# A change to a kernel

A Trainium2 kernel in raw Bass. Each change is traced through the code before it is run; then its result is given, and at the end why.

## The inputs

From the reference program:

~~~python
kernel_name = 'mk_gnn_resnorm_d4_gnn_r8_66adf8'
~~~

The reference program's inputs, by name, type and shape:

~~~text
x: float32 [6250, 64]
src: int32 [206250]
dst: int32 [206250]
edge_attr_16: float32 [206250, 16]
edge_attr_64: float32 [206250, 64]
edge_weight: float32 [206250]
L0_gnn_emb_ea: float32 [16, 64]
L0_gnn_Wl0: float32 [64, 64]
L0_gnn_bl0: float32 [64]
L0_gnn_Wr0: float32 [64, 64]
L0_gnn_Wl1: float32 [64, 64]
L0_gnn_bl1: float32 [64]
L0_gnn_Wr1: float32 [64, 64]
L0_gnn_Wl2: float32 [64, 64]
L0_gnn_bl2: float32 [64]
L0_gnn_Wr2: float32 [64, 64]
L1_gnn_W1_0: float32 [64, 64]
L1_gnn_W2_0: float32 [64, 64]
L1_gnn_W1_1: float32 [64, 64]
L1_gnn_W2_1: float32 [64, 64]
L3_gnn_W1: float32 [64, 64]
L3_gnn_as1: float32 [8, 8]
L3_gnn_ad1: float32 [8, 8]
L3_gnn_b1: float32 [64]
L3_gnn_W2: float32 [64, 64]
L3_gnn_as2: float32 [8, 8]
L3_gnn_ad2: float32 [8, 8]
L3_gnn_b2: float32 [64]
L3_gnn_W3: float32 [64, 64]
L3_gnn_as3: float32 [8, 8]
L3_gnn_ad3: float32 [8, 8]
L3_gnn_b3: float32 [64]
~~~

## The kernel

This version passes the check below. Parts that the changes do not touch are left out, as marked.

~~~python
import itertools
import numpy as np
import concourse.bass as bass
from concourse import mybir
from concourse.alu_op_type import AluOpType as ALU
from contextlib import ExitStack
F32 = mybir.dt.float32
B16 = mybir.dt.bfloat16
I32 = mybir.dt.int32
ACT = mybir.ActivationFunctionType
AX = mybir.AxisListType.X
N, E, D, EA, H, C = 6250, 206250, 64, 16, 8, 8
P = 128
G = 7
GE = G * P
NG = -(-E // GE)
# ... lines 17 to 19 left out
NP = NCH * CH
TC = CH // P
WIN = 32
SUB = P // H
NSUB = WIN // SUB
R = 3
RR = 6
ROW = D + H
BIG = float(2 ** 50)
EPS = 1e-5
SLOPE = 0.2
PARTS = 3
PART = NG // PARTS
TS = NP // P
GB = 4
SL = 112
MW = 120
NBK = 46
PC = 4
NPC = TS // PC
PW = D + 4
# ... lines 41 to 50 stand in the diff
SAGE_BLOCKS = 43
PAIRS = NBK // 2
NOTE = 2
SLW = P
LISTED = NG - GB * SAGE_BLOCKS
GC = 13
NGC = TS // GC
assert TS == PC * NPC and TS == GC * NGC and NG == PARTS * PART and 2 * NG <= 512
# ... lines 59 to 65 stand in the diff
def bc(ap, shape, axis):
    return ap.unsqueeze(axis).broadcast_to(shape)
class Sem:
    def __init__(self, handle):
        self.handle, self.base = handle, 0
    def at(self, count):
        return self.base + count
    def done(self, total):
        self.base += total
def due(count):
    return not isinstance(count, int) or count > 0
class Chain:
    def __init__(self, engine, sem):
        self.engine, self.sem, self.n, self.offset, self.per = engine, sem, 0, 0, 0
# ... lines 80 to 83 left out
    def mark(self, ins):
        self.n += 1
        ins.then_inc(self.sem.handle, 1)
    def join(self):
        self.engine.wait_ge(self.sem.handle, self.sem.at(self.offset + self.n))
    def close(self):
        n, self.n = self.n, 0
        return n
def build(nc, A, out):
    ctx = ExitStack()
    with ctx:
        def sb(name, shape, dt=F32):
            return ctx.enter_context(nc.sbuf_tensor(name, shape, dt))
        def sem(name):
            return Sem(ctx.enter_context(nc.semaphore(name)))
        def dram(name, shape, dt=F32):
            return nc.dram_tensor(name, shape, dt, kind="Internal").ap()
        node_table = dram("node_table", (NP, D))
        gat_table = dram("gat_table", (NP, ROW))
# ... lines 103 to 108 stand in the diff
        xT = sb("xT", [P, NP])
        X = sb("X", [P, NP // P, D])
# ... lines 111 to 115 left out
        widest = sb("widest", [P, 1])
        bad = sb("bad", [P, 2])
        bad16 = sb("bad16", [P, 1], B16)
# ... lines 119 to 121 left out
        widest_i = sb("widest_i", [1, 1], I32)
        shift = sb("shift", [P, 1])
        base_col = sb("base_col", [P, 1])
        far_rel = sb("far_rel", [P, G])
        ident = sb("ident", [P, P])
# ... lines 127 to 132 stand in the diff
        iota = counts[:, 0:WIN]
        part = sb("part", [P, 1])
# ... lines 135 to 137 left out
        pick = sb("pick", [P, SUB])
        heads = sb("heads", [P, H])
        widen = sb("widen", [H, ROW])
# ... lines 141 to 156 left out
        work = sb("work", [P, 3 * R * GE])
# ... lines 158 to 162 left out
        rep = sb("rep", [P, G, P])
# ... lines 164 to 182 left out
        def lay(region, sizes):
# ... lines 184 to 187 left out
            assert at <= region.shape[1]
            return rings
# ... lines 190 to 195 stand in the diff
        Y_parts = [in_parts(x) for x in parts_later]
        X_parts = [in_parts(x) for x in [X[:].rearrange("p t d -> p (t d)")[:, 0:TS * D // 2], X[:].rearrange("p t d -> p (t d)")[:, TS * D // 2:],
                                         work[:, 3 * R * GE - TS * D // 2:]]]
# ... lines 199 to 203 left out
        pay, aux_sel, meta, rem3, noted = lay(scratch[:], [(GB, G * PW), (2, G * WIN), (2, GB * G * (PW - D)), (3, GB * G), (2, TS * NOTE)])
# ... lines 205 to 213 left out
        hot = sb("hot", [P, GB * G, TS], B16)
# ... lines 215 to 221 left out
        GT = GB * G
        both = spare_y[:, 0:GT * (TS + GT)].rearrange("p (j n) -> p j n", n=TS + GT)
        same, sooner = [spare_y[:, GT * (TS + GT) + i * GT * GT // 2:GT * (TS + GT) + (i + 1) * GT * GT // 2].bitcast(B16
                        ).rearrange("p (j n) -> p j n", n=GT) for i in range(2)]
# ... lines 226 to 232 left out
        at = lay_cols + 2 * G * H
# ... lines 234 to 249 left out
        bank = {i: ctx.enter_context(nc.psum_tensor(f"bank{i}", [P, 512], F32)) for i in [4, 5, 6, 7]}
        bank[0], bank[1], bank[2], bank[3] = scores2[:, 0:512], scores2[:, 512:1024], scores[:, 0:512], scores[:, 512:1024]
        s_load = sem("inputs_loaded")
        s_x = sem("nodes_loaded")
        s_ve = sem("vector_chain")
# ... lines 255 to 261 left out
        s_sources = sem("sources_listed")
# ... lines 263 to 265 left out
        s_attr = [sem(f"attributes_loaded{i}") for i in range(RR)]
        s_attr_bin = [sem(f"binned_attributes_loaded{i}") for i in range(GB)]
        s_attr64 = [sem(f"wide_attributes_loaded{i}") for i in range(R)]
        s_ids = [sem(f"sources_loaded{i}") for i in range(2)]
        s_blank = [sem(f"bins_blanked{i}") for i in range(2)]
        s_binned = [sem(f"edges_binned{i}") for i in range(GB)]
        s_pays = [sem(f"cells_or_one_hots_loaded{i}") for i in range(RR)]
        s_kept = [sem(f"adjacency_kept{i}") for i in range(R)]
# ... lines 274 to 284 stand in the diff
                 "once", "prod_ready", "mean_ready", "cleared", "nodes_ready", "tile_ready", "x_ready", "act_ready", "kept",
# ... lines 286 to 294 stand in the diff
        loads += [(pair[k][h * D:(h + 1) * D, :], A[n]) for k in pairs for h, n in enumerate(pairs[k])]
        loads += [(attend[k][:, 0:D], A["G" + k]) for k in "132"]
        assert PARTS <= TC
# ... lines 298 to 300 left out
        with nc.Block() as block:
            @block.sync
            def _(sp):
                sp.dma_start(Y[:], A["x"].rearrange("(p t) d -> p t d", t=TS)).then_inc(s_x.handle, 16)
                sp.dma_start(group_dst.rearrange("p (h e) -> p h e", h=PARTS),
                             A["dst_rows"].rearrange("(h p) e -> p h e", p=PART)).then_inc(s_load.handle, 16)
                sp.dma_start(dst_i, A["dst"]).then_inc(s_load.handle, 16)
                sp.dma_start(later_i, A["dst"][LAYERS:P, :]).then_inc(s_load.handle, 16)
                for o, i in loads:
                    sp.dma_start(o, i).then_inc(s_load.handle, 16)
            @block.gpsimd
            def _(po):
                link = Chain(po, q["nodes_split"])
                high, middle, low = X_parts
                po.wait_ge(s_x.handle, 16)
                link(nc.gpsimd.tensor_copy(high, Y[:]))
                link(nc.gpsimd.tensor_tensor(Y[:], Y[:], high, ALU.subtract))
                link(nc.gpsimd.tensor_copy(middle, Y[:]))
                link(nc.gpsimd.tensor_tensor(low, Y[:], middle, ALU.subtract))
            @block.vector
            def _(ve):
# ... lines 322 to 327 stand in the diff
                    src = group_dst[:, h * GE:(h + 1) * GE]
                    link.mark(nc.vector.tensor_reduce(ends[:, 0, h:h + 1], src, AX, ALU.min))
# ... lines 330 to 337 left out
                link.mark(nc.vector.memset(ones16[:], 1.0))
                link.mark(nc.vector.memset(maxrank[:], 0.0))
# ... lines 340 to 345 stand in the diff
                for i in range(RR):
                    link.mark(nc.vector.memset(cells[i], 1.0))
# ... lines 348 to 374 left out
                nc.vector.tensor_scalar(bad16[:], bad[:, 0:1], 1.0, None, ALU.min).then_inc(q["bad_counted"].handle, 1)
# ... lines 376 to 382 left out
                for i, k in enumerate("132"):
                    link(nc.vector.tensor_copy(attend[k][:, D:D + 40], bank[3][0:D, i * 40:(i + 1) * 40]))
# ... lines 385 to 391 stand in the diff
                for i, k in enumerate("132"):
# ... lines 393 to 395 left out
                pe.wait_ge(q["bad_counted"].handle, 1)
                nc.tensor.matmul(bank[4][:, 0:1], ones16[:], bad16[:],
                                 start=True, stop=True).then_inc(q["bad_summed"].handle, 1)
# ... lines 399 to 410 left out
        def slot_total(s, ring, n=NG):
            return n // ring + (s < n % ring)
# ... lines 413 to 481 left out
                def _(po):
                    def group(g, base=0.0):
                        po.wait_ge(f_load.handle, f_load.at((g + 1) * 16 * n_load))
                        po.sem_inc(s_passed.handle, 1)
                        for j in range(G):
                            nc.gpsimd.indirect_dma_start(rows[0][:, j, 0:D], None, table,
                                                         bass.IndirectOffsetOnAxis(idx[:, j:j + 1], 0)
                                                         ).then_inc(f_rows.handle, 16)
                    further(po, group, whole=NG)
# ... lines 491 to 559 left out
                def _(po):
                    def group(g, base=0.0):
                        po.wait_ge(f_load.handle, f_load.at((g + 1) * 32 + 16 * NCH))
                        po.sem_inc(s_passed.handle, 1)
                        for j in range(G):
                            nc.gpsimd.indirect_dma_start(rows[0][:, j, :], None, gat_table,
                                                         bass.IndirectOffsetOnAxis(idx[:, j:j + 1], 0)
                                                         ).then_inc(f_rows.handle, 16)
                    further(po, group, whole=NG)
# ... lines 569 to 702 left out
        def laps(per, u, it, j, ring):
            k = per * u + j
            return k % ring, it * (per * UB // ring) + k // ring
        def wait(engine, *pairs):
            some = [(s, c) for s, c in pairs if due(c)]
            for s, c in some:
                engine.wait_ge(s.handle, s.at(c))
            if any(not isinstance(c, int) for s, c in some):
                engine.sem_inc(s_passed.handle, 1)
        def sage_pass(name, table, nodes, B, spares, first_pass=False):
# ... lines 713 to 731 left out
            pieces = NPC * B
            solid_pieces = NPC * PAIRS if first_pass else 0
            def solid(b):
                return first_pass and b % 2 == 0
            def solid_before(qn):
                b, i = divmod(qn, NPC)
# ... lines 738 to 746 stand in the diff
            sums = [bank[5]] if first_pass else [bank[5], bank[7]]
            JR, SR = len(joint), len(sums)
            HALVES = 1 if first_pass else 2
            def half_sums(u, half):
# ... lines 751 to 757 stand in the diff
            added = []
            for b in range(B):
# ... lines 760 to 778 left out
            with nc.Block() as block:
                @block.sync
                def _(sp):
# ... lines 782 to 794 left out
                    def aux_load(b, u, it, j):
                        g = (GB + 1) * b + j
                        s, lap = laps(GB + 1, u, it, j, R)
# ... lines 798 to 800 left out
                    def near_load(b, u, it, i):
                        qn = NPC * b + i
                        s, lap = laps(NPC, u, it, i, RR)
                        wait(sp, (q["fetched"], qn - RR + 1))
                        sp.dma_start(near_later[s], near_table[ds(b, 1), :, i * PC * SLW:(i + 1) * PC * SLW].rearrange("o p f -> (o p) f")
                                     ).then_inc(s_row[s].handle, 16)
                    def near_keep(b, u, it, i):
                        qn = NPC * b + i
                        s, lap = laps(NPC, u, it, i, R)
# ... lines 810 to 820 stand in the diff
                                if i == 0 and ranked_ahead(b):
                                    source_load(b + RANK_LEAD, u + RANK_LEAD)
# ... lines 823 to 846 left out
                    if first_pass:
# ... lines 848 to 853 stand in the diff
                def _(po):
                    def scatter(b, u):
                        for r in range(GB):
                            m = GB * b + r
                            wait(po, (q["pay_ready"], m + 1), (q["slot_ready"], b + 1),
# ... lines 859 to 884 left out
                def _(pe):
                    def spread_cells(qn, b, u, it, i):
                        s, lap = laps(NPC, u, it, i, RR)
# ... lines 888 to 891 left out
                        last.then_inc(q["spread"].handle, 1)
                    def fetch(qn, b, u, it, i):
                        k = NPC * u + i
                        s, lap = laps(NPC, u, it, i, RR)
                        found = near[k % R] if first_pass else near_later[s]
                        wait(pe, (q["near_ready"], qn + 1) if first_pass else (s_row[s], 16 * lap + 16), (q["joined"], qn - JR + 1))
                        for c in range(PC):
                            for n, part_of in enumerate(nodes):
# ... lines 900 to 909 stand in the diff
                        last.then_inc(q["adj_ready"].handle, 1)
                    def add_cells(b, u, i):
                        qn, k = NPC * b + i, NPC * u + i
                        wait(pe, (q["cells_ready"], qn + 1), (q["far_hot_ready"], qn + 1),
# ... lines 914 to 927 left out
                    def plain_sums(n):
# ... lines 929 to 935 left out
                        last.then_inc(q["sum_ready"].handle, 1)
# ... lines 937 to 942 left out
                    def rank_event(b):
# ... lines 944 to 951 stand in the diff
                        wait(pe, (s_attr_bin[r], 16 * (b + 1)), (q["pay_ready"], m),
                             *([(q["rows_free"], b - LEAD + 1)] if r == 2 else []))
                        nc.tensor.matmul(bank[0][:, 0:G * D], attr_bin[r][0:G * EA, :], emb[:], start=True, stop=True
                                         ).then_inc(q["bin_ea_ready"].handle, 1)
                    def aux_event(b, u, it, j):
                        g = (GB + 1) * b + j
                        s, lap = laps(GB + 1, u, it, j, R)
                        wait(pe, (s_attr64[s], 16 * lap + 16), (q["auxsel_ready"], g + 1), (q["auxacc_done"], g))
# ... lines 960 to 964 left out
                    def body(b, u, it):
                        ahead = after(b, u, it, LEAD)
                        for i in range(NPC):
# ... lines 968 to 983 left out
                            if first_pass and not (begun and i < 2):
# ... lines 985 to 990 stand in the diff
                                    if n == 0 and k == 0 and begun:
# ... lines 992 to 1012 left out
                def _(ve):
                    link = Chain(ve, s_ve)
                    ready_further(ve)
                    def near_cells(qn, b, u, it, i):
                        k = NPC * u + i
                        s, lap = laps(NPC, u, it, i, R)
# ... lines 1019 to 1025 stand in the diff
                        wait(ve, (q["fetched"], qn + 1), (q["cells_summed"], qn - RR + 1))
                        nc.vector.tensor_tensor(cellf[s][0:SL, :, 0:D], joint[k % JR][0:SL, 0:PC * D].rearrange("p (c d) -> p c d", d=D),
                                                payf[s][0:SL, :, 0:D], ALU.add).then_inc(q["joined"].handle, 1)
                    def turned_cells(qn, k, s):
                        qs = solid_before(qn)
                        wait(ve, (q["adj_ready"], qs - R + 1))
                        nc.vector.tensor_tensor(turned[qs % R][0:SL, :].rearrange("p (c m) -> p c m", m=P), bc(counts[0:SL, 1:P + 1], [SL, PC, P], 1),
                                                bc(payf[s][0:SL, :, D], [SL, PC, P], 2), ALU.is_equal).then_inc(q["turned_ready"].handle, 1)
# ... lines 1034 to 1041 left out
                    def plain_add(n):
                        s, lap = n % RR, n // RR
# ... lines 1044 to 1065 left out
                        nc.vector.scalar_tensor_tensor(rem[:, :], quot[:], -float(TS), ids[b % 2][:], ALU.mult, ALU.add).then_inc(q["ids_split"].handle, 1)
# ... lines 1067 to 1069 left out
                    def describe(b):
# ... lines 1071 to 1078 left out
                        nc.vector.memset(of_block[:, :, 3], 0.0).then_inc(q["meta_ready"].handle, 1)
                    def same_bins(b):
                        link.mark(nc.vector.tensor_tensor(same, bc(rem[:, :], [P, GT, GT], 1), bc(rem[:, :], [P, GT, GT], 2), ALU.is_equal))
                    def sooner_in_bins(b):
                        link.join()
# ... lines 1084 to 1090 stand in the diff
                        link(nc.vector.tensor_reduce(ranks[:, :], both, AX, ALU.add))
                        nc.vector.scalar_tensor_tensor(slots[b % RANK_LEAD][:], ranks[:, :], float(TS), remb[:, :], ALU.mult, ALU.add
                                                       ).then_inc(q["slot_ready"].handle, 1)
# ... lines 1094 to 1117 left out
                        nc.vector.tensor_tensor(w, w, aux_sum, ALU.add).then_inc(q["auxacc_done"].handle, 1)
                    def body(b, u, it):
                        ahead = after(b, u, it, LEAD)
                        for i in range(NPC):
                            qn, k = NPC * b + i, NPC * u + i
                            s, lap = laps(NPC, u, it, i, RR)
# ... lines 1124 to 1137 left out
                            if first_pass:
                                if not (isinstance(b, int) and qn + 2 >= pieces):
                                    near_cells(qn + 2, *spot(b, u, it, i, 2))
# ... lines 1141 to 1147 stand in the diff
                    if first_pass:
                        near_cells(0, 0, 0, 0, 0)
# ... lines 1150 to 1162 left out
                def _(ac):
# ... lines 1164 to 1168 left out
                    def weigh(qn, k, s):
                        qs = solid_before(qn)
# ... lines 1171 to 1175 left out
                    def cells_load(b, u, it, i):
                        qn = NPC * b + i
                        s, lap = laps(NPC, u, it, i, RR)
# ... lines 1179 to 1185 left out
                    def rectify(qn, s):
                        wait(ac, (q["joined"], qn + 1))
                        nc.scalar.activation(cellf[s][0:SL, :, 0:D], cellf[s][0:SL, :, 0:D], ACT.Relu).then_inc(q["cells_ready"].handle, 1)
                    def keep(b, u, it, i):
                        qs = solid_before(NPC * b + i)
                        s, lap = qs % R, qs // R
                        wait(ac, (q["adj_ready"], qs + 1), (s_kept[s], 16 * lap))
# ... lines 1193 to 1202 stand in the diff
                            wait(ac, (q["noted"], NPC * (m + 1)))
                            ac.dma_start(notes[ds(m, 1), :, :].rearrange("o p f -> (o p) f"), noted[m % 2][0:SL, :]).then_inc(s_notes[m % 2].handle, 16)
                    def pack(b, u, r):
                        m = GB * b + r
                        wait(ac, (q["bin_ea_ready"], m + 1), (s_binned[r], 16 * G * b), (q["meta_ready"], b + 1))
                        nc.scalar.activation(binf[r][:, :, 0:D], bank[0][:, 0:G * D].rearrange("p (j d) -> p j d", d=D), ACT.Copy)
                        nc.scalar.activation(binf[r][:, :, D:PW], meta[u % 2][:, r * G:(r + 1) * G, :], ACT.Copy).then_inc(q["pay_ready"].handle, 1)
# ... lines 1210 to 1213 left out
                    def body(b, u, it):
# ... lines 1215 to 1217 left out
                        for i in range(NPC):
                            qn, k = NPC * b + i, NPC * u + i
                            s, lap = laps(NPC, u, it, i, RR)
# ... lines 1221 to 1228 left out
                                note(qn, b, i, s)
                            if i > 1 and solid(b):
# ... lines 1231 to 1236 stand in the diff
                        for b in range(LEAD + 1):
                            blank(b, b)
# ... lines 1239 to 1247 left out
                    if first_pass:
                        for i in range(R):
# ... lines 1250 to 1255 stand in the diff
                if not first_pass:
                    s_row[s].done(16 * slot_total(s, RR, pieces))
# ... lines 1258 to 1266 left out
            if first_pass:
                for s in range(R):
                    s_kept[s].done(16 * slot_total(s, R, solid_pieces))
                    s_row_kept[s].done(16 * slot_total(s, R, pieces))
# ... lines 1271 to 1278 stand in the diff
                @block.vector
                def _(ve):
                    link = Chain(ve, s_ve)
                    link(nc.vector.tensor_reduce(bad[:, 0:1], maxrank[:], AX, ALU.max))
                    nc.vector.tensor_scalar(bad16[:], bad[:, 0:1], float(SL), None, ALU.is_ge).then_inc(q["bad_counted"].handle, 1)
                    ve.wait_ge(q["bad_summed"].handle, 2)
                    link(nc.vector.tensor_scalar(bad[:, 1:2], bank[4][:, 0:1], 1.0, float(WIN), ALU.min, ALU.mult))
                    link(nc.vector.tensor_tensor(widest[:], widest[:], bad[:, 1:2], ALU.max))
                    link(nc.vector.tensor_copy(widest_i[:], widest[0:1, :]))
                    s_ve.total = link.close()
                @block.tensor
                def _(pe):
# ... lines 1291 to 1296 stand in the diff
            beside, pieces = n1 - 1, NPC * PAIRS
            begin = [beside * m // PAIRS for m in range(PAIRS + 1)]
# ... lines 1299 to 1351 left out
                def _(po):
                    def gather(n, s, lap):
                        wait(po, (q["msg_ready"], n - RR + 1))
                        for k in range(G):
                            nc.gpsimd.indirect_dma_start(rows[s][:, k, 0:D], None, table,
                                                         bass.IndirectOffsetOnAxis(listed_of(n + g0, k), 0)
                                                         ).then_inc(s_rows[s].handle, 16)
                    for n in range(n1):
                        gather(n, n % RR, n // RR)
# ... lines 1361 to 1646 left out
                def _(po):
                    low(po, *split[1:])
                @block.sync
                def _(sp):
                    for c in range(NCH):
                        store_nodes(sp, c, tiles(c) if last_one else Y[:, c * TC:(c + 1) * TC, :])
# ... lines 1653 to 1677 left out
                def _(ve):
                    for c in range(NCH):
                        ve.wait_ge(q["prod_ready"].handle, q["prod_ready"].at(c + 1))
                        nc.vector.memset(accT[LO, span(c)], 0.0).then_inc(q["cleared"].handle, 1)
                    for c in range(NCH):
                        ve.wait_ge(q["nodes_ready"].handle, q["nodes_ready"].at(c + 1))
                        nc.vector.tensor_copy(Y[:, c * TC:(c + 1) * TC, :], by_tile(turns_out[c % 2])).then_inc(q["tile_ready"].handle, 1)
                        if c:
                            rest(ve, c - 1, *split)
                    rest(ve, NCH - 1, *split)
                @block.gpsimd
                def _(po):
                    low(po, *split[1:])
                @block.tensor
                def _(pe):
                    hidden(pe, "g0")
                    pe.wait_ge(q["act_ready"].handle, q["act_ready"].at(NCH))
                    for c in range(NCH):
                        if due(c - 1):
                            pe.wait_ge(q["tile_ready"].handle, q["tile_ready"].at(c - 1))
                        for t in range(TC):
                            last = nc.tensor.matmul(turns_out[c % 2][:, t * D:(t + 1) * D], strided(accT, HI, c * TC + t), pair["g0"][HI, :],
                                                    start=True, stop=True)
                        last.then_inc(q["nodes_ready"].handle, 1)
                @block.scalar
                def _(ac):
                    hidden_act(ac, accT)
                    for c in range(NCH):
                        high_and_middle(ac, c, *split)
                    middle(ac, NCH - 1, *split[1:])
                @block.sync
                def _(sp):
                    for c in range(NCH):
                        store_nodes(sp, c, Y[:, c * TC:(c + 1) * TC, :])
# ... lines 1712 to 1740 left out
        def gin_dense1():
            with nc.Block() as block:
# ... lines 1743 to 1774 left out
                def _(po):
                    nc.gpsimd.memset(accT[D:ROW, :], 1.0).then_inc(q["cleared"].handle, 1)
# ... lines 1777 to 1822 left out
                @block.sync
# ... lines 1824 to 1830 stand in the diff
            q["cleared"].done(1)
# ... lines 1832 to 1836 left out
        def gat_dense(k, nxt):
            bias = col["gb" + k]
# ... lines 1839 to 1907 left out
                    def _(po):
                        for c in range(NCH):
                            po.wait_ge(q["prod_ready"].handle, q["prod_ready"].at(c + 1))
                            nc.gpsimd.memset(chunk(accT, slice(D, ROW), c), 1.0).then_inc(q["cleared"].handle, 1)
# ... lines 1912 to 1945 left out
                def _(sp):
                    def body(g):
                        if due(g - R + 1):
                            sp.wait_ge(q["selT_ready"].handle, q["selT_ready"].at(g - R + 1))
                        for h, n in enumerate(QUADS):
                            tiles_of = A["dst_rows"][ds(g, 1), h * QUAD * P:(h * QUAD + n) * P].rearrange("o (j e) -> (o j) e", e=P)
                            sp.dma_start(quads[g % R][0:n * WIN, h * P:(h + 1) * P], bc(tiles_of, [n, WIN, P], 1)
                                         ).then_inc(s_bA[g % R].handle, 16)
                    for g in range(NG):
                        body(g)
# ... lines 1956 to 1993 left out
                        nc.tensor.matmul(turned, tops[g % 2], ident[:], start=True, stop=True).then_inc(q["turned_max_ready"].handle, 1)
# ... lines 1995 to 2153 left out
                        nc.vector.tensor_tensor(w, w, wide[g % 2][0:ROW, 0:WIN], ALU.add).then_inc(q["acc_done"].handle, 1)
# ... lines 2155 to 2210 left out
def constants():
# ... lines 2212 to 2215 left out
    c["c_part32"] = (p[:, None] % WIN).astype(f)
    c["c_quad"] = (p[:, None] // WIN == np.arange(QUAD)[None]).astype(f)
# ... lines 2218 to 2223 stand in the diff
        w[h, h * C:(h + 1) * C] = 1
        w[h, D + h] = 1
# ... lines 2226 to 2274 left out
~~~

## The check

Each version is built for the chip and then run in the instruction-level simulator with its race detector on. The run must end, and the outputs must be finite and agree with the reference within bounds. A version can fail by a data race, a semaphore race, a deadlock, NaN or inf, wrong values, a read of memory that it has not written, or a refusal by the build. The simulator fills memory that was never written with NaN and refuses most reads of bytes that still belong to an earlier tile. The race detector takes semaphore waits and drains, with what follows from them, as order. Queue order serves between TensorE's matmuls and transposes, except in the row-tile case below; on another engine it does not order a compute instruction's write after an earlier compute instruction's read, whatever the distance. It also counts as data races, when nothing orders them, two engines on one PSUM bank and 32-partition quadrant, reads included; two matmuls from different row tiles of one tiling mode into one bank and quadrant; and two Pool instructions in which different Q7 cores both read or both write the same 16 partitions, the cores being counted from each operand's start partition. A wait on an engine's compute instruction covers its earlier compute instructions. Most reads of SBUF or PSUM bytes last written under another tensor's name are refused, padding included.

## Change 1, to the kernel above

~~~diff
--- before.py
+++ after.py
@@ -41,10 +41,17 @@
 UB = 6
 LEAD = 2
 RANK_LEAD = 3
-GR = 12
+GR = 8
 LAYERS = 10
 SPARE_DEGREE = 46
 SR = 8
+CELL_LAYERS = 8
+CELL_BLOCKS = 16
+LAG = 19
+LAST = 35
+HOTS = 6
+FARS = 4
+HALVES_OF = [7, NPC - 7]
 QUAD = P // WIN
 QUADS = [QUAD, G - QUAD]
 BLOADS = 16 * len(QUADS)
@@ -59,7 +66,7 @@
 assert SPARE_DEGREE <= G * LAYERS and (EP - E) // SPARE_DEGREE < WIN and EP - E < GE
 assert N * 2521 < 1 << 24 and all(n * 2521 >> 17 == n // TS for n in range(N))
 assert NG - GB * NBK == NBK + 1 and NBK == 2 * PAIRS
-assert SAGE_BLOCKS <= NBK
+assert SAGE_BLOCKS <= NBK and CELL_BLOCKS < PAIRS
 assert NBK % UB and SAGE_BLOCKS % UB and RR == UB and RR % R == 0 and RR * (NG // RR) < NG
 def ds(start, size):
     return bass.ds(start, size)
@@ -103,6 +110,8 @@
         bins = dram("bins", ((NBK * SL + GB * GE) * TS, PW))
         adj = dram("adj", (PAIRS, P, TS * MW))
         notes = dram("notes", (PAIRS, SL, TS * NOTE))
+        far_table = dram("far_table", (CELL_BLOCKS, SL, TS * MW))
+        far_turned = dram("far_turned", (CELL_BLOCKS, P, TS * SLW), B16)
         near_table = dram("near_table", (NBK, P, TS * SLW), B16)
         accT = sb("accT", [P, NP])
         auxT = sb("auxT", [P, NP])
@@ -127,6 +136,10 @@
         counts = sb("counts", [P, P + 1])
         ident16 = sb("ident16", [P, P], B16)
         layers = sb("layers", [P, LAYERS])
+        cell_layers = sb("cell_layers", [P, CELL_LAYERS])
+        lowest_layers = sb("lowest_layers", [P, CELL_LAYERS])
+        minus_part1 = sb("minus_part1", [P, 1])
+        one = sb("one", [P, 1])
         earlier16 = sb("earlier16", [P, P], B16)
         ones16 = sb("ones16", [P, P], B16)
         part1 = sb("part1", [P, 1])
@@ -190,6 +203,9 @@
         far_hot, cells, pays = lay(xT[:], [(RR, PC * MW), (RR, PC * PW), (RR, PC * PW)])
         near, turned, adj_out, attr64, attr_first, attr_bin = lay(work[:], [
             (R, PC * SLW // 2), (R, PC * P), (R, PC * MW), (R, G * D), (R, P), (GB, P)])
+        at_turn = R * (PC * SLW // 2 + PC * P + PC * MW + G * D + P) + GB * P
+        apart_of = work[:, at_turn:at_turn + PC * SL]
+        far_turns = [work[:, at_turn + PC * SL + i * PC * SLW // 2:at_turn + PC * SL + (i + 1) * PC * SLW // 2].bitcast(B16) for i in range(R)]
         near_later, attr_later, parts_later = lay(work[:], [(RR, PC * SLW // 2), (RR, P), (3, TS * D // 2)])
         near, near_later = [[x.bitcast(B16) for x in ring] for ring in (near, near_later)]
         in_parts = lambda x: x.bitcast(B16).rearrange("p (t d) -> p t d", d=D)
@@ -274,11 +290,14 @@
         s_block = [sem(f"stored_piece_loaded{i}") for i in range(2 * NGC)]
         s_row = s_block[0:RR]
         s_near = s_pays
+        s_far_kept = s_block[0:RR]
+        s_turn_kept = [sem(f"turned_one_hots_kept{i}") for i in range(R)]
+        s_cell_hot, s_cell_far, s_table = s_attr[0:HOTS], s_block[0:FARS], s_block[FARS:FARS + 2]
         s_notes = s_gtab
-        names = ["bad_counted", "bad_summed", "ids_split", "bins_hot", "meta_ready", "ranked", "slot_ready", "bin_ea_ready", "pay_ready",
-                 "above_ready", "layers_ready", "dense_ready", "tops_ready", "turned_max_ready", "spread", "near_ready", "fetched", "joined", "cells_ready", "far_hot_ready", "weighed", "turned_ready", "adj_ready",
+        names = ["bad_counted", "bad_summed", "ids_split", "bins_hot", "bin_groups_apart", "meta_ready", "ranked", "slot_ready", "bin_ea_ready", "pay_ready",
+                 "far_spread", "far_apart", "far_turned", "above_ready", "layers_ready", "dense_ready", "tops_ready", "turned_max_ready", "spread", "near_ready", "fetched", "joined", "cells_ready", "far_hot_ready", "weighed", "turned_ready", "adj_ready",
                  "adj_out_ready", "cells_summed", "half_added", "accumulated", "auxsel_ready",
-                 "rows_free", "ea_ready", "sum_ready", "aux_ready", "sel_ready", "pre_ready", "msg_ready", "acc_done",
+                 "rows_free", "ea_ready", "sum_ready", "aux_ready", "sel_ready", "msg_ready", "acc_done",
                  "auxacc_done",
                  "shift_ready", "colsT_ready", "avm_ready", "res_ready", "wide_ready",
                  "edge_ready", "z_done", "zpos_ready", "p_ready", "selT_ready",
@@ -286,9 +305,14 @@
                  "root_asked", "root_done", "scored", "gtile_ready", "back_ready", "taken", "scaled", "inverted", "count_ready",
                  "noted", "blocks_summed", "nodes_split", "high_ready", "rest_ready", "middle_ready", "low_ready"]
         q = {n: sem(n) for n in names}
+        for again, of_first_pass in [("cells_layered", "adj_ready"), ("layers_reduced", "turned_ready"), ("top_ready", "weighed"), ("cell_max_turned", "adj_out_ready"),
+                                     ("cell_shift_ready", "slot_ready"), ("column_parts_ready", "pay_ready"), ("cell_values_ready", "bin_ea_ready"), ("cell_z_ready", "aux_ready"),
+                                     ("cell_z_clamped", "auxsel_ready"), ("cell_p_ready", "auxacc_done"), ("cell_p_copied", "meta_ready"), ("cell_out_ready", "ids_split"),
+                                     ("cell_out_turned", "ranked"), ("cell_factor_ready", "bins_hot"), ("cell_columns_ready", "spread"), ("cell_msg_ready", "joined")]:
+            q[again] = q[of_first_pass]
         earlier = work[:, R * GE:R * GE + P]
         loads = [(ident[:], A["c_ident"]), (counts[:], A["c_counts"]), (earlier, A["c_earlier"]), (part[:], A["c_part"]), (part32[:], A["c_part32"]), (quad[:], A["c_quad"]), (subnode[:], A["c_subnode"]),
-                 (pick[:], A["c_pick"]), (heads[:], A["c_heads"]), (widen[:], A["c_widen"]), (layers[:], A["c_layers"]),
+                 (pick[:], A["c_pick"]), (heads[:], A["c_heads"]), (widen[:], A["c_widen"]), (layers[:], A["c_layers"]), (cell_layers[:], A["c_cell_layers"]),
                  (denom[:], A["c_denom"]), (counted[:], A["c_counted"]), (blk[:], A["c_blk"]), (emb[:], A["emb"]), (wgt[:], A["wgt"]), (listed[:], A["src_cols"][:, (NG - LISTED) * G:]),
                  (cols[0:D, :], A["cols"]), (cols[D:P, :], A["cols"])]
         loads += [(wm[n][:], A[n]) for n in wm]
@@ -322,6 +346,7 @@
                 link = Chain(ve, s_ve)
                 for i in range(R):
                     link.mark(nc.vector.memset(near[i], 0.0))
+                    link.mark(nc.vector.memset(far_turns[i], 0.0))
                 ve.wait_ge(s_load.handle, s_load.at(16 * (len(loads) + 3)))
                 ends = st[0:PART, 0:2, 0:PARTS]
                 for h in range(PARTS):
@@ -340,6 +365,8 @@
                 link.mark(nc.vector.tensor_copy(ident16[:], ident[:]))
                 link.mark(nc.vector.tensor_copy(earlier16[:], earlier))
                 link.mark(nc.vector.tensor_scalar(part1[:], part[:], 1.0, None, ALU.add))
+                link.mark(nc.vector.tensor_scalar(minus_part1[:], part[:], -1.0, -1.0, ALU.mult, ALU.add))
+                link.mark(nc.vector.memset(one[:], 1.0))
                 link.mark(nc.vector.tensor_scalar(blockbase[:], counts[:, 0:NBK], float(SL * TS), None, ALU.mult))
                 for i in range(R):
                     link.mark(nc.vector.memset(msg[i][:], 1.0))
@@ -385,7 +412,7 @@
                 s_ve.total = link.close()
             @block.tensor
             def _(pe):
-                pe.wait_ge(s_ve.handle, s_ve.at(R + 4 * PARTS + 8 + R + RR + 9))
+                pe.wait_ge(s_ve.handle, s_ve.at(2 * R + 4 * PARTS + 10 + R + RR + 9))
                 all_ones = ybuf[0:PART, 0:2, :].rearrange("p a b -> p (a b)")
                 nc.tensor.matmul(bank[0][:, 0:2 * NG], all_ones, abuf[0:PART, 0:2 * NG],
                                  start=True, stop=True).then_inc(s_pe.handle, 1)
@@ -738,9 +765,17 @@
                 return NPC * ((b + 1) // 2) + (0 if b % 2 else i)
             def airy_before(qn):
                 return qn - solid_before(qn)
+            def turned_too(b):
+                return first_pass and b % 2 == 1 and b // 2 < CELL_BLOCKS
+            def turned_before(qn):
+                b, i = divmod(qn, NPC)
+                return NPC * min(b // 2, CELL_BLOCKS) + (i if turned_too(b) else 0)
+            def far_kept_before(qn, s):
+                return sum(turned_too(x // NPC) for x in range(s, qn, RR))
             cellf = [c.rearrange("p (k w) -> p k w", w=PW) for c in cells]
             payf = [c.rearrange("p (k w) -> p k w", w=PW) for c in pays]
             lo16 = [c.bitcast(B16).rearrange("p (k w) -> p k w", w=2 * PW)[0:SL, :, 2 * D + 1:2 * D + 2] for c in pays]
+            far16 = [x.bitcast(B16).rearrange("p (k w) -> p k w", w=2 * NOTE)[0:SL, :, 1:2] for x in noted]
             binf = [c.rearrange("p (j w) -> p j w", w=PW) for c in pay]
             spread, adj_sum = [bank[2], bank[1]], bank[4]
             joint = [bank[3]] if first_pass else [bank[3], bank[4], bank[2]]
@@ -751,7 +786,7 @@
                 return sums[u % SR][half * D:half * D + width, 0:MW]
             plain_sum = bank[6][0:width, 0:WIN]
             aux_sum = bank[7][D:P, 0:WIN]
-            rank_sum = bank[6][:, D:D + TS]
+            rank_sum = bank[6][:, D:D + GB * TS]
             stored = bins[0:NBK * SL * TS, :].rearrange("(b p t) w -> b p (t w)", p=SL, t=TS)
             def due_at(b, i):
                 return [begin[b] + j for j, at in enumerate(at_plain[groups_of(b)]) if at == i]
@@ -810,11 +845,19 @@
                         wait(sp, (q["near_ready"], qn + 1))
                         sp.dma_start(near_table[ds(b, 1), :, i * PC * SLW:(i + 1) * PC * SLW].rearrange("o p f -> (o p) f"), near[s]
                                      ).then_inc(s_row_kept[s].handle, 16)
+                    def far_keep(b, u, it, i):
+                        qn = NPC * b + i
+                        s, lap = laps(NPC, u, it, i, RR)
+                        wait(sp, (q["far_hot_ready"], qn + 1))
+                        sp.dma_start(far_table[ds(b // 2, 1), :, i * PC * MW:(i + 1) * PC * MW].rearrange("o p f -> (o p) f"), far_hot[s][0:SL, :]
+                                     ).then_inc(s_far_kept[s].handle, 16)
                     def body(b, u, it):
                         ahead = after(b, u, it, LEAD)
                         for i in range(NPC):
                             if first_pass:
                                 near_keep(b, u, it, i)
+                                if turned_too(b):
+                                    far_keep(b, u, it, i)
                             elif not (isinstance(b, int) and NPC * b + i + RR >= pieces):
                                 near_load(*spot(b, u, it, i, RR))
                             if first_pass:
@@ -848,6 +891,8 @@
                         aux_load(*end, 0)
                         for i in range(R):
                             sp.wait_ge(s_row_kept[i].handle, s_row_kept[i].at(16 * slot_total(i, R, pieces)))
+                        for s in range(RR):
+                            wait(sp, (s_far_kept[s], 16 * far_kept_before(pieces, s)))
                     elif name == "sage2":
                         sp.wait_ge(s_x.handle, 32)
                 @block.gpsimd
@@ -900,10 +945,17 @@
                                 last = nc.tensor.matmul(joint[k % JR][0:SLW, c * D:(c + 1) * D], found[:, c * SLW:(c + 1) * SLW],
                                                         part_of[:, i * PC + c, :], start=n == 0, stop=n == 2)
                         last.then_inc(q["fetched"].handle, 1)
+                    def turn_far(b, u, i):
+                        qn, m = NPC * b + i, b // 2
+                        wait(pe, (q["noted"], NPC * m + i + 1), (q["far_apart"], turned_before(qn)), (q["adj_out_ready"], solid_before(qn)))
+                        for c in range(PC):
+                            last = nc.tensor.matmul(adj_sum[:, c * SL:(c + 1) * SL], far16[m % 2][:, i * PC + c, :].broadcast_to([SL, P]),
+                                                    ident16[0:SL, 0:SL], start=True, stop=True)
+                        last.then_inc(q["far_spread"].handle, 1)
                     def adjacency(b, u, i):
                         qn, k = NPC * b + i, NPC * u + i
                         qs = solid_before(qn)
-                        wait(pe, (q["weighed"], qs + 1), (q["far_hot_ready"], qn + 1), (q["adj_out_ready"], qs))
+                        wait(pe, (q["weighed"], qs + 1), (q["far_hot_ready"], qn + 1), (q["adj_out_ready"], qs), (q["far_apart"], turned_before(qn)))
                         for c in range(PC):
                             last = nc.tensor.matmul(adj_sum[:, c * MW:(c + 1) * MW], turned[qs % R][0:SL, c * P:(c + 1) * P],
                                                     far_hot[k % RR][0:SL, c * MW:(c + 1) * MW], start=True, stop=True)
@@ -944,8 +996,11 @@
                         n = b - RANK_LEAD
                         wait(pe, (q["bins_hot"], b + 1), (q["slot_ready"], b),
                              *([(q["accumulated"], before["group", n - 1] + 1)] if n > 0 else []))
-                        for j in range(GT):
-                            last = nc.tensor.matmul(rank_sum, earlier16[:], hot[:, j, :], start=j == 0, stop=j == GT - 1)
+                        for r in range(GB):
+                            of_group = rank_sum[:, r * TS:(r + 1) * TS]
+                            for j in range((r + 1) * G):
+                                last = nc.tensor.matmul(of_group, (earlier16 if j >= r * G else ones16)[:], hot[:, j, :],
+                                                        start=j == 0, stop=j == (r + 1) * G - 1)
                         last.then_inc(q["ranked"].handle, 1)
                     def bin_event(b, u, r):
                         m = GB * b + r
@@ -985,6 +1040,8 @@
                                 earlier_piece = two_before(b, u, it, i)
                                 if solid(earlier_piece[0]):
                                     adjacency(*earlier_piece)
+                                elif turned_too(earlier_piece[0]):
+                                    turn_far(*earlier_piece)
                             if i in flush:
                                 n = flush.index(i)
                                 for k in range(flush[n - 1] if n else 0, i + 1):
@@ -1019,7 +1076,7 @@
                         wait(ve, (q["spread"], qn + 1), (q["fetched"], qn - R + 1), (s_row_kept[s], 16 * lap))
                         nc.vector.tensor_scalar(near[k % R].rearrange("p (c m) -> p c m", m=SLW)[:, :, 0:SL], spread[k % 2][:, 0:PC * SL].rearrange("p (c m) -> p c m", m=SL), part1[:], None, ALU.is_equal).then_inc(q["near_ready"].handle, 1)
                     def far_cells(qn, s, lap):
-                        wait(ve, (s_pays[s], 16 * lap + 16), (q["cells_summed"], qn - RR + 1), *([(q["adj_ready"], solid_before(qn - RR + 1))] if first_pass and qn >= RR else []))
+                        wait(ve, (s_pays[s], 16 * lap + 16), (q["cells_summed"], qn - RR + 1), *([(q["adj_ready"], solid_before(qn - RR + 1)), (s_far_kept[s], 16 * far_kept_before(qn, s))] if first_pass and qn >= RR else []))
                         nc.vector.tensor_tensor(far_hot[s][0:SL, :].rearrange("p (c m) -> p c m", m=MW), bc(counts[0:SL, 1:MW + 1], [SL, PC, MW], 1),
                                                 bc(payf[s][0:SL, :, D + 1], [SL, PC, MW], 2), ALU.is_equal).then_inc(q["far_hot_ready"].handle, 1)
                     def join(qn, k, s):
@@ -1084,7 +1141,8 @@
                         link.mark(nc.vector.tensor_tensor(both[:, :, TS:], same, sooner, ALU.mult))
                     def earlier_in_bins(b):
                         wait(ve, (q["ranked"], b + 1))
-                        link.mark(nc.vector.tensor_tensor(both[:, :, 0:TS], bc(rank_sum, [P, GT, TS], 1), hot[:], ALU.mult))
+                        link.mark(nc.vector.tensor_tensor(both[:, :, 0:TS].rearrange("p (r j) t -> p r j t", r=GB), bc(rank_sum.rearrange("p (r t) -> p r t", t=TS), [P, GB, G, TS], 2),
+                                                          hot[:].rearrange("p (r j) t -> p r j t", r=GB), ALU.mult))
                     def place(b):
                         link.join()
                         wait(ve, *[(s_binned[r], 16 * G * (b - RANK_LEAD + 1)) for r in range(GB)])
@@ -1141,7 +1199,11 @@
                             if ranked_ahead(b):
                                 rank_part(b + RANK_LEAD, i)
                     if first_pass:
-                        nc.vector.tensor_tensor(sooner, bc(counts[:, 0:GT], [P, GT, GT], 1), bc(counts[:, 0:GT], [P, GT, GT], 2), ALU.is_lt)
+                        nc.vector.tensor_tensor(sooner, bc(counts[:, 0:GT], [P, GT, GT], 1), bc(counts[:, 0:GT], [P, GT, GT], 2), ALU.is_lt).then_inc(q["bin_groups_apart"].handle, 1)
+                        ve.wait_ge(q["bin_groups_apart"].handle, 1)
+                        for r in range(1, GB):
+                            nc.vector.memset(sooner[:, r * G:(r + 1) * G, 0:r * G], 0.0).then_inc(q["bin_groups_apart"].handle, 1)
+                        ve.wait_ge(q["bin_groups_apart"].handle, GB)
                         for b in range(RANK_LEAD):
                             for i in range(NPC):
                                 rank_part(b, i)
@@ -1193,10 +1255,21 @@
                         nc.scalar.activation(adj_out[s], adj_sum[:, 0:PC * MW], ACT.Copy).then_inc(q["adj_out_ready"].handle, 1)
                         wait(ac, (q["adj_out_ready"], qs + 1))
                         ac.dma_start(adj[ds(b // 2, 1), :, i * PC * MW:(i + 1) * PC * MW].rearrange("o p f -> (o p) f"), adj_out[s]).then_inc(s_kept[s].handle, 16)
+                    def keep_turned(b, i):
+                        qt = turned_before(NPC * b + i)
+                        s, lap = qt % R, qt // R
+                        wait(ac, (q["far_spread"], qt + 1), (q["far_turned"], qt))
+                        nc.scalar.activation(apart_of, adj_sum[:, 0:PC * SL], ACT.Square, bias=minus_part1[:]).then_inc(q["far_apart"].handle, 1)
+                        wait(ac, (q["far_apart"], qt + 1), (s_turn_kept[s], 16 * lap))
+                        nc.scalar.activation(far_turns[s].rearrange("p (c m) -> p c m", m=SLW)[:, :, 0:SL], apart_of.rearrange("p (c m) -> p c m", m=SL), ACT.Relu,
+                                             bias=one[:], scale=-1.0).then_inc(q["far_turned"].handle, 1)
+                        wait(ac, (q["far_turned"], qt + 1))
+                        ac.dma_start(far_turned[ds(b // 2, 1), :, i * PC * SLW:(i + 1) * PC * SLW].rearrange("o p f -> (o p) f"), far_turns[s]
+                                     ).then_inc(s_turn_kept[s].handle, 16)
                     def note(qn, b, i, s):
                         m = b // 2
                         if i == 0:
-                            wait(ac, (s_notes[m % 2], 16 * (m // 2)))
+                            wait(ac, (s_notes[m % 2], 16 * (m // 2)), (q["far_spread"], NPC * min(m - 1, CELL_BLOCKS)))
                         nc.scalar.activation(noted[m % 2][0:SL, i * PC * NOTE:(i + 1) * PC * NOTE].rearrange("p (k w) -> p k w", w=NOTE),
                                              payf[s][0:SL, :, D + 1:D + 1 + NOTE], ACT.Copy).then_inc(q["noted"].handle, 1)
                         if i == NPC - 1:
@@ -1231,6 +1304,10 @@
                                 keep(b, u, it, i - 2)
                             elif i < 2 and b and solid(b - 1):
                                 keep(*after(b, u, it, -1), NPC + i - 2)
+                            if i > 1 and turned_too(b):
+                                keep_turned(b, i - 2)
+                            elif i < 2 and b and turned_too(b - 1):
+                                keep_turned(b - 1, NPC + i - 2)
                             if not (isinstance(b, int) and qn + RR >= pieces):
                                 cells_load(*spot(b, u, it, i, RR))
                     if first_pass:
@@ -1250,6 +1327,8 @@
                             ac.wait_ge(s_kept[i].handle, s_kept[i].at(16 * slot_total(i, R, solid_pieces)))
                         for i in range(2):
                             ac.wait_ge(s_notes[i].handle, s_notes[i].at(16 * slot_total(i, 2, PAIRS)))
+                        for i in range(R):
+                            ac.wait_ge(s_turn_kept[i].handle, 16 * slot_total(i, R, NPC * CELL_BLOCKS))
             for s in range(RR):
                 s_rows[s].done(16 * G * slot_total(s, RR, n1))
                 s_pays[s].done(16 * slot_total(s, RR, pieces))
@@ -1271,8 +1350,19 @@
                 for s in range(2):
                     s_notes[s].done(16 * slot_total(s, 2, PAIRS))
                 q["noted"].done(pieces - solid_pieces)
+                for s in range(RR):
+                    s_far_kept[s].done(16 * far_kept_before(pieces, s))
+                for x in ["adj_ready", "turned_ready", "weighed", "adj_out_ready"]:
+                    q[x].done(solid_pieces)
+                for x in ["slot_ready", "ids_split", "ranked", "bins_hot", "meta_ready"]:
+                    q[x].done(B)
+                for x in ["pay_ready", "bin_ea_ready"]:
+                    q[x].done(GB * B)
+                for x in ["aux_ready", "auxsel_ready", "auxacc_done"]:
+                    q[x].done(NG)
                 s_ve.done((6 + 2 + 3) * B)
                 overflow()
+                repeats()
             sum_further(name, table, True, first_pass)
         def overflow():
             with nc.Block() as block:
@@ -1291,6 +1381,35 @@
                     pe.wait_ge(q["bad_counted"].handle, 2)
                     nc.tensor.matmul(bank[4][:, 0:1], ones16[:], bad16[:], start=True, stop=True).then_inc(q["bad_summed"].handle, 1)
             s_ve.done(s_ve.total)
+        def repeats():
+            with nc.Block() as block:
+                rows_of, wide_of = SL - CELL_LAYERS, CELL_BLOCKS * TS
+                here, later = [work[0:rows_of, i * wide_of * NOTE:(i + 1) * wide_of * NOTE].rearrange("p (m k w) -> p m k w", k=TS, w=NOTE) for i in range(2)]
+                equal = work[0:rows_of, 2 * wide_of * NOTE:2 * wide_of * NOTE + wide_of]
+                @block.sync
+                def _(sp):
+                    for i, x in enumerate([here, later]):
+                        sp.dma_start(x.rearrange("p m k w -> p m (k w)"), notes[0:CELL_BLOCKS, i * CELL_LAYERS:i * CELL_LAYERS + rows_of, :].rearrange("m p f -> p m f")
+                                     ).then_inc(s_sources.handle, 16)
+                @block.vector
+                def _(ve):
+                    link = Chain(ve, s_ve)
+                    link(nc.vector.memset(bad16[:], 0.0))
+                    ve.wait_ge(s_sources.handle, s_sources.at(32))
+                    link(nc.vector.scalar_tensor_tensor(equal.rearrange("p (m k) -> p m k", k=TS), later[:, :, :, 0], 0.5, here[:, :, :, 0], ALU.max, ALU.is_equal))
+                    link(nc.vector.tensor_reduce(bad[0:rows_of, 0:1], equal, AX, ALU.max))
+                    nc.vector.tensor_copy(bad16[0:rows_of, :], bad[0:rows_of, 0:1]).then_inc(q["bad_counted"].handle, 1)
+                    ve.wait_ge(q["bad_summed"].handle, 3)
+                    link(nc.vector.tensor_scalar(bad[:, 1:2], bank[4][:, 0:1], 1.0, float(WIN), ALU.min, ALU.mult))
+                    link(nc.vector.tensor_tensor(widest[:], widest[:], bad[:, 1:2], ALU.max))
+                    link(nc.vector.tensor_copy(widest_i[:], widest[0:1, :]))
+                    s_ve.total = link.close()
+                @block.tensor
+                def _(pe):
+                    pe.wait_ge(q["bad_counted"].handle, 3)
+                    nc.tensor.matmul(bank[4][:, 0:1], ones16[:], bad16[:], start=True, stop=True).then_inc(q["bad_summed"].handle, 1)
+            s_ve.done(s_ve.total)
+            s_sources.done(32)
         def gin_pass(name, table, nodes):
             g0 = GB * NBK
             n1 = NG - g0
@@ -1824,7 +1943,7 @@
                 def _(sp):
                     sp.dma_start(edge_sources, A["src_cols"]).then_inc(s_sources.handle, 16)
                     attend_sp(sp)
-                    sp.wait_ge(s_sources.handle, 16)
+                    sp.wait_ge(s_sources.handle, s_sources.at(16))
             s_ve.done(s_ve.total)
             for i in range(2):
                 s_gtab[i].done(16 * slot_total(i, 2, NCH))
@@ -2218,6 +2337,7 @@
     c["c_subnode"] = (p[:, None] // H + SUB * np.arange(NSUB)[None]).astype(f)
     c["c_pick"] = (p[:, None] // H == np.arange(SUB)[None]).astype(f)
     c["c_layers"] = (p[:, None] % LAYERS == np.arange(LAYERS)[None]).astype(f)
+    c["c_cell_layers"] = (p[:, None] % CELL_LAYERS == np.arange(CELL_LAYERS)[None]).astype(f)
     c["c_heads"] = (p[:, None] % H == np.arange(H)[None]).astype(f)
     w = np.zeros((H, ROW), f)
     for h in range(H):
~~~

### Trace

1. Hunks in order, without judgement.
 - Constants: `GR` goes from 12 to 8. `CELL_LAYERS`, `CELL_BLOCKS = 16`, `HOTS`, `FARS` and `HALVES_OF` are new. One assert gains a condition.
 - DRAM: `far_table` and `far_turned`.
 - SBUF: `cell_layers`, `lowest_layers`, `minus_part1`, `one`.
 - Views of `work`: `at_turn`, `apart_of`, `far_turns`.
 - Semaphores: `s_far_kept` (= `s_block[0:RR]`), `s_turn_kept`, aliases in `q`, new names; `pre_ready` goes.
 - Setup: memsets of `far_turns` and `one`, a `tensor_scalar` for `minus_part1`; the PE wait count changes.
 - `sage_pass`: helpers, `far16`, wider `rank_sum`, `far_keep` (SP), `turn_far` (PE, bank 4), rank groups (PE, bank 6), waits in `far_cells`, `earlier_in_bins`, masked `sooner`, `keep_turned` (ACT), final waits, `done` calls.
 - `repeats()`: a new block. `gin_dense1`: the wait uses a base. One new constant array.

2. Sizes.
 - The assert `n * 2521 >> 17 == n // TS` gives 131072/2521 = 51.99, so TS = 52. It equals 4·13 and 13·4, so NPC = 13 and NGC = 4.
 - G = 7, GE = 896, NG = 231, PART = 77, PAIRS = 23, GT = 28.
 - `work` has 3·3·896 = 8064 fp32 columns.
 - The new condition of the assert holds: 16 < 23.

3. Where do the new `work` views lie?
 - `at_turn = R * (PC * SLW // 2 + PC * P + PC * MW + G * D + P) + GB * P` = 3·(256+512+480+448+128)+512 = 5984. That equals the end of the `lay` list (768+1536+1440+1344+384+512 = 5984), so the laid rings stay clear.
 - `apart_of` is 5984 to 6432.
 - `far_turns[0]` is 6432 to 6688, `[1]` is 6688 to 6944, `[2]` is 6944 to 7200. All fit under 8064.

4. Does anything else use columns 5984 to 7200 at that time?
 - The third entry of `X_parts` is `work[:, 3 * R * GE - TS * D // 2:]`. TS·D/2 = 1664, so it starts at 8064 − 1664 = 6400 and runs to 8064.
 - It therefore covers all three `far_turns` slots and the last 32 columns of `apart_of`.
 - Both are views of the one tensor `work` on all 128 partitions, so these are the same bytes.

5. Who writes them in the setup block?
 - Pool: `high, middle, low = X_parts`, then `po.wait_ge(s_x.handle, 16)`, and last `link(nc.gpsimd.tensor_tensor(low, Y[:], middle, ALU.subtract))`. This writes 6400 to 8064.
 - Vector: at the very start, `link.mark(nc.vector.memset(near[i], 0.0))` and now `link.mark(nc.vector.memset(far_turns[i], 0.0))`. The latter writes 6432 to 7200. Both stand before `ve.wait_ge(s_load.handle, ...)`.

6. Is there an order between these writes?
 - Pool's only waits are on the x load and on its own chain `nodes_split`. The whole Pool block is printed, and it never waits on `s_ve`.
 - The Vector memsets follow no printed wait and no wait on `nodes_split`. The block's opening up to them stands in the diff.
 - The engines are independent processors ordered only by semaphores; the Trainium skill, "Trainium Architecture — The Big Picture", states this and calls unsynced access to the same memory a real hazard.
 - The memset usually runs earlier, since Pool waits for a DMA, but timing is not order. This is a write against a write with nothing between them.
 - The old memset of `near[i]` touched only 0 to 768 and met no such partner, so the conflict is new.

7. Does the overlap also do harm later?
 - `fetch` reads `part_of[:, i * PC + c, :]` from three parts, `stop=n == 2`. Which tuple the first pass receives is in lines left out, but `X_parts` is built only in setup and matches three `nodes`.
 - If `X_parts` is that tuple, ACT's `keep_turned` writes `apart_of` and `far_turns[s]` in block 1, over the low parts. PE would then fetch wrong low parts for later blocks, and those reads would be unordered with the ACT writes too. That is a second consequence, later in time.

8. Do the PE setup counts agree? One memset per slot (R = 3) and two marks (`minus_part1`, `one`) are added. The wait goes from `R + ... + 8` to `2 * R + ... + 10`. The count closes.

9. `far_keep` and `far_cells`.
 - Piece 13 (block 1, i = 0) has slot 1. SP waits `far_hot_ready` ≥ 14 and stores to `far_table[0]`.
 - Piece 19, same slot: `far_kept_before(19, 1)` counts x = 1, 7, 13, which gives 1, so the wait is 16. The overwrite follows the store, and each slot has one DMA in flight.
 - The last turned block is 31, and b//2 = 15 is in bounds. SP waits for the totals at the end.

10. `turn_far` and `keep_turned` on bank 4.
 - For b = 1, i = 0: `noted` ≥ 1, `far_apart` ≥ 0, `adj_out_ready` ≥ 13 (all of block 0).
 - For b = 2, i = 0: `adjacency` waits `far_apart` ≥ 13, so PE and ACT alternate on the bank.
 - Output columns are 4·112 = 448, within one bank. Squares of (far − p − 1) followed by relu(1 − sq) give a one-hot.
 - ACT waits `far_apart` qt+1 before reading `apart_of`, and `far_turned` qt before overwriting it.
 - `note` at m = 2 waits `far_spread` ≥ 13, which covers m = 0's readers of `noted[0]`.

11. Rank groups.
 - `rank_sum` becomes columns 64 to 272 of bank 6, clear of `plain_sum` at 0 to 32.
 - Each group's matmuls run in sequence, so a later `start` clears bits only after the earlier group has ended. "PSUM — Partial Sum Buffer" in the Trainium skill says that only bits are cleared, so finished data stays.
 - Masking `sooner[:, r*G:(r+1)*G, 0:r*G]` matches the ones added through `ones16`. It is ordered by `bin_groups_apart`.

12. `repeats()`.
 - It reads `notes[0:16]` after the stores are awaited. `here` and `later` take 1664 columns each from 0, and `equal` takes 832.
 - `bad16` is zeroed with a link, and the third counts of `bad_counted` and `bad_summed` agree.
 - `s_sources.done(32)` goes with the based wait in `gin_dense1`.

13. Build: the four small SBUF tensors add about 72 bytes per partition, and two semaphores are added net (the smaller `GR` drops four of `s_rows`). The totals are in lines left out. The operands seen are legal for their engines.

14. Weighing: the setup-block overlap of `far_turns` (6432 to 7200) with the low third of `X_parts` (6400 to 8064) is present on every schedule, since Vector and Pool write it with no semaphore between. It is also met first. Wrong low parts in the first pass would come only later. The forecast is a data race in the setup block.

Verdict before the run: it fails with a data race (chance of passing: 4 in 100).

### Result

The version failed with a data race.

~~~text
RaceCondition: Single-core race (core 0)
WRITE(work) without proper synchronization with prior op WRITE(work) which is DVE instruction #2, but this WRITE is only synchronized with DVE instructions through #0.
Prior Instruction I-106 : DVE Memset out=[dt.uint32@work_set+6432:[[8064, 128], [1, 256]]] mode=Const constant=0  update:S[vector_chain]++1
Current Instruction I-101 :  PL TensorTensor wait:S[nodes_split]>=3 out=[dt.bfloat16@work_set+12800:[[16128, 128], [1, 3328]]] in=[dt.float32@Y_set:[[3328, 128], [1, 3328]], dt.bfloat16@X_set+3328:[[6656, 128], [1, 3328]]] op=AluOpType.subtract  update:S[nodes_split]++1
~~~

## Trying a fix

Steps 3 to 6 found this fault. The prior DVE Memset at work+6432 is `far_turns[0]`; the current Pool TensorTensor at bf16 element 12800, fp32 column 6400, writes `low` over 3328 elements. A repair must move `apart_of` and the ring off `low`, which also removes step 7's overlap.

~~~diff
--- before.py
+++ after.py
@@ -204,7 +204,5 @@
         near, turned, adj_out, attr64, attr_first, attr_bin = lay(work[:], [
             (R, PC * SLW // 2), (R, PC * P), (R, PC * MW), (R, G * D), (R, P), (GB, P)])
-        at_turn = R * (PC * SLW // 2 + PC * P + PC * MW + G * D + P) + GB * P
-        apart_of = work[:, at_turn:at_turn + PC * SL]
-        far_turns = [work[:, at_turn + PC * SL + i * PC * SLW // 2:at_turn + PC * SL + (i + 1) * PC * SLW // 2].bitcast(B16) for i in range(R)]
+        far_turns = [x[:, 0:PC * SLW // 2].bitcast(B16) for x in adj_out]
         near_later, attr_later, parts_later = lay(work[:], [(RR, PC * SLW // 2), (RR, P), (3, TS * D // 2)])
         near, near_later = [[x.bitcast(B16) for x in ring] for ring in (near, near_later)]
@@ -347,5 +345,4 @@
                 for i in range(R):
                     link.mark(nc.vector.memset(near[i], 0.0))
-                    link.mark(nc.vector.memset(far_turns[i], 0.0))
                 ve.wait_ge(s_load.handle, s_load.at(16 * (len(loads) + 3)))
                 ends = st[0:PART, 0:2, 0:PARTS]
@@ -413,5 +410,5 @@
             @block.tensor
             def _(pe):
-                pe.wait_ge(s_ve.handle, s_ve.at(2 * R + 4 * PARTS + 10 + R + RR + 9))
+                pe.wait_ge(s_ve.handle, s_ve.at(R + 4 * PARTS + 10 + R + RR + 9))
                 all_ones = ybuf[0:PART, 0:2, :].rearrange("p a b -> p (a b)")
                 nc.tensor.matmul(bank[0][:, 0:2 * NG], all_ones, abuf[0:PART, 0:2 * NG],
@@ -948,13 +945,13 @@
                     def turn_far(b, u, i):
                         qn, m = NPC * b + i, b // 2
-                        wait(pe, (q["noted"], NPC * m + i + 1), (q["far_apart"], turned_before(qn)), (q["adj_out_ready"], solid_before(qn)))
+                        wait(pe, (q["noted"], NPC * m + i + 1), (q["far_turned"], turned_before(qn)), (q["adj_out_ready"], solid_before(qn)))
                         for c in range(PC):
-                            last = nc.tensor.matmul(adj_sum[:, c * SL:(c + 1) * SL], far16[m % 2][:, i * PC + c, :].broadcast_to([SL, P]),
-                                                    ident16[0:SL, 0:SL], start=True, stop=True)
+                            last = nc.tensor.matmul(adj_sum[:, c * SLW:(c + 1) * SLW], far16[m % 2][:, i * PC + c, :].broadcast_to([SL, P]),
+                                                    ident16[0:SL, 0:SLW], start=True, stop=True)
                         last.then_inc(q["far_spread"].handle, 1)
                     def adjacency(b, u, i):
                         qn, k = NPC * b + i, NPC * u + i
                         qs = solid_before(qn)
-                        wait(pe, (q["weighed"], qs + 1), (q["far_hot_ready"], qn + 1), (q["adj_out_ready"], qs), (q["far_apart"], turned_before(qn)))
+                        wait(pe, (q["weighed"], qs + 1), (q["far_hot_ready"], qn + 1), (q["adj_out_ready"], qs), (q["far_turned"], turned_before(qn)))
                         for c in range(PC):
                             last = nc.tensor.matmul(adj_sum[:, c * MW:(c + 1) * MW], turned[qs % R][0:SL, c * P:(c + 1) * P],
@@ -1252,5 +1249,5 @@
                         qs = solid_before(NPC * b + i)
                         s, lap = qs % R, qs // R
-                        wait(ac, (q["adj_ready"], qs + 1), (s_kept[s], 16 * lap))
+                        wait(ac, (q["adj_ready"], qs + 1), (s_kept[s], 16 * lap), (s_turn_kept[s], 16 * slot_total(s, R, turned_before(NPC * b + i))))
                         nc.scalar.activation(adj_out[s], adj_sum[:, 0:PC * MW], ACT.Copy).then_inc(q["adj_out_ready"].handle, 1)
                         wait(ac, (q["adj_out_ready"], qs + 1))
@@ -1260,7 +1257,7 @@
                         s, lap = qt % R, qt // R
                         wait(ac, (q["far_spread"], qt + 1), (q["far_turned"], qt))
-                        nc.scalar.activation(apart_of, adj_sum[:, 0:PC * SL], ACT.Square, bias=minus_part1[:]).then_inc(q["far_apart"].handle, 1)
-                        wait(ac, (q["far_apart"], qt + 1), (s_turn_kept[s], 16 * lap))
-                        nc.scalar.activation(far_turns[s].rearrange("p (c m) -> p c m", m=SLW)[:, :, 0:SL], apart_of.rearrange("p (c m) -> p c m", m=SL), ACT.Relu,
+                        nc.scalar.activation(adj_sum[:, 0:PC * SLW], adj_sum[:, 0:PC * SLW], ACT.Square, bias=minus_part1[:]).then_inc(q["far_apart"].handle, 1)
+                        wait(ac, (q["far_apart"], qt + 1), (s_turn_kept[s], 16 * lap), (s_kept[s], 16 * slot_total(s, R, solid_before(NPC * b + i))))
+                        nc.scalar.activation(far_turns[s], adj_sum[:, 0:PC * SLW], ACT.Relu,
                                              bias=one[:], scale=-1.0).then_inc(q["far_turned"].handle, 1)
                         wait(ac, (q["far_turned"], qt + 1))
~~~

The ring moves into `adj_out`, below column 3744, with each store awaited before the other kind of piece reuses its slot. The square stays in bank 4, which PE takes back after `far_turned`. Four 128-column products fill the bank and make the padding zero, so the setup memsets go and the PE count drops by R. The new risks are the cross-counts and faults in left-out lines; the printed order of the ScalarE pieces supports the counts. Chance of passing: 80 in 100.

The patched version passed the check.

The pass confirms that the setup race is gone and that no other one shows; the patched version was not run on a chip. The patch cures the fault. It gives up overlap: PE now waits for the Relu as well as the Square before it reuses bank 4, and the two kinds of kept piece share three slots. The full-width products and the cross-counts were tested only together. The printed code shows no other place to mend; left-out lines were not read.

## Why change 1 failed

The deciding rule is that accesses of two engines to the same bytes, at least one of them a write, need a semaphore order between them; it comes from the Trainium skill's architecture page and from the check's own terms, which also take drains as order. Before the change, disjoint columns protected this block: Vector's early memsets of `near` stayed in columns 0 to 768 of `work`, far below `low`, so they needed no wait.

A chip is exposed too: the skill calls unsynchronised access to the same memory a real hazard. A late memset would zero part of `low`. In either order one buffer's setup is lost: with the memset first, `low` replaces the zeros meant for the padding columns that `keep_turned` stores. Chip effects are not run.

The trace in hindsight. The forecast was right. Steps 4 to 6 decided it, and the message confirms the first slot's pair exactly. Step 7 rests on a left-out call, the `nodes` handed to the first pass; it stays likely and not run. The patched version lacks that second overlap, since `far_turns` lies in `adj_out` and the square stays in bank 4. Step 13's space and semaphore totals rested on left-out lines; the failing version was built and simulated, which settles that doubt. The failing run did not settle steps 8 to 12. The patched version's pass supports them where it kept their lines, but it changed the waits and the width of step 10 and lowered the count of step 8 by R.

To carry over. When a change carves new views out of a shared buffer's free tail, check every other view that reaches the same bytes, including those measured from the buffer's end. Find which engines read or write those views, from the block where the new view is first initialised onwards, and which wait orders those accesses with the new ones.
